# Prune phase: row-block pruning and row sums divided over the Vector, GpSimd and Scalar engines

A Trainium2 kernel in raw Bass, reviewed for correctness before it was run.

## The reference

~~~python
import numpy as np
import jax
import jax.numpy as jnp
def _softmax(x, axis=-1):
    return jax.nn.softmax(x, axis=axis)
def _gelu(x):
    return jax.nn.gelu(x, approximate=True)
def _silu(x):
    return jax.nn.silu(x)
def _sigmoid(x):
    return jax.nn.sigmoid(x)
def _layernorm(x, axis=-1, eps=1e-05):
    m = jnp.mean(x, axis=axis, keepdims=True)
    v = jnp.var(x, axis=axis, keepdims=True)
    return (x - m) / jnp.sqrt(v + eps)
def _scatter_add(tgt, idx, src, axis=0):
    return tgt.at[idx].add(src)
def _segment_sum(src, seg, n):
    return jax.ops.segment_sum(src, seg, n)
kernel_name = 'mk_adj_resnorm_d4_adj_r2_c8e243'
def setup_inputs(seed: int=0):
    np.random.seed(seed)
    _w = jnp.asarray
    def _rec_inputs():
        import jax
        import jax.numpy as jnp
        _gk = jax.random.key(seed)
        x = -0.000929 + 1 * jax.random.normal(jax.random.fold_in(_gk, 1), (4096, 64), jnp.float32)
        _a = jax.random.bernoulli(jax.random.fold_in(_gk, 2), 0.000976562, (4096, 4096))
        _a = jnp.logical_or(_a, jnp.swapaxes(_a, -1, -2))
        _a = jnp.logical_or(_a, jnp.eye(4096, dtype=bool))
        _af = _a.astype(jnp.float32)
        _af = _af * jax.random.uniform(jax.random.fold_in(_gk, 3), (4096, 4096), jnp.float32, 0.05, 1)
        adj = _af
        return (x, adj)
    x, adj = _rec_inputs()
    def _L0_gnn_setup():
        import jax, jax.numpy as jnp
        import numpy as np
        N = 8192
        F_IN = 64
        F_OUT = 64
        key = jax.random.key(seed)
        k1, k2, k3 = jax.random.split(key, 3)
        inp = jax.random.normal(k1, (N, F_IN), dtype=jnp.float32)
        adj = jax.random.uniform(k2, (N, N), dtype=jnp.float32)
        limit = np.sqrt(6.0 / (F_IN + F_OUT)).astype(np.float32)
        W = jax.random.uniform(k3, (F_IN, F_OUT), dtype=jnp.float32, minval=-limit, maxval=limit)
        b = jnp.zeros((F_OUT,), dtype=jnp.float32)
        return {'input': inp, 'adj': adj, 'W': W, 'b': b}
    _L0_gnn_all = _L0_gnn_setup()
    _L0_gnn_in = {k: v for k, v in _L0_gnn_all.items() if k in ('W', 'b')}
    del _L0_gnn_all
    def _L1_gnn_setup():
        import jax, jax.numpy as jnp
        import numpy as np
        N = 8192
        D_IN = 64
        D_OUT = 64
        EDGE_P = 0.002
        key = jax.random.key(seed)
        kx, ka, kw = jax.random.split(key, 3)
        X = jax.random.normal(kx, (N, D_IN), dtype=jnp.float32)
        adj = (jax.random.uniform(ka, (N, N)) < EDGE_P).astype(jnp.float32)
        W = jax.random.normal(kw, (D_OUT, 2 * D_IN), dtype=jnp.float32) * (1.0 / np.sqrt(2 * D_IN))
        return {'X': X, 'adj': adj, 'W': W}
    _L1_gnn_all = _L1_gnn_setup()
    _L1_gnn_in = {k: v for k, v in _L1_gnn_all.items() if k in ('W',)}
    del _L1_gnn_all
    def _L2_gnn_setup():
        import jax, jax.numpy as jnp
        import numpy as np
        N = 2048
        D = 64
        NUM_LAYERS = 2
        THETA0 = 0.000244
        THETA_MAX = 0.0003
        LAM = 0.1
        TAU = 1.0
        EPS = 1e-06
        H_DENSITY = 0.005
        def _safe_norm(x, axis):
            return jnp.sqrt(jnp.maximum(jnp.sum(x * x, axis=axis), 1e-16))
        def _layer(x, H, W, Theta, Wq, bq, Wv, bv, iteration):
            scale = D ** (-0.5)
            theta_base = THETA0 + (1.0 - np.exp(-LAM * iteration)) * (THETA_MAX - THETA0)
            th_comp = theta_base
            th_edge = min(theta_base, 0.8)
            th_node = min(theta_base, 0.7)
            structural = _safe_norm(x @ W, axis=1)
            Q = x @ Wq + bq
            V = x @ Wv + bv
            edge_feat = H.T @ V
            att = Q @ edge_feat.T * scale * H
            att = jax.nn.softmax(att, axis=1)
            att_scores = att.mean(axis=0)
            importance = 0.5 * structural + 0.5 * att_scores
            comp_scores = jax.nn.softmax(importance / TAU)
            comp_mask = comp_scores >= th_comp
            x_comp = x * comp_mask[:, None]
            nrm = jnp.maximum(_safe_norm(x_comp, axis=1), 1e-08)
            xn = x_comp / nrm[:, None]
            cos = xn @ xn.T
            edge_scores = jax.nn.softmax(cos * H / TAU, axis=1)
            edge_mask = (edge_scores >= th_edge) & comp_mask[:, None]
            H_pruned = H * edge_mask
            connectivity = H_pruned.sum(axis=1)
            feat_mag = _safe_norm(x_comp, axis=1)
            node_scores = jax.nn.softmax(connectivity * feat_mag / TAU)
            connected = (H_pruned * edge_mask).sum(axis=1) > 0
            node_mask = (node_scores >= th_node) & connected
            x_final = x_comp * node_mask[:, None]
            vdeg = jnp.maximum(H_pruned.sum(axis=1), EPS)
            edeg = jnp.maximum(H_pruned.sum(axis=0), EPS)
            dv_isqrt = 1.0 / jnp.sqrt(vdeg)
            de_inv = 1.0 / edeg
            transformed = x_final @ W
            agg = H_pruned.T * dv_isqrt[None, :] @ transformed
            agg = agg * de_inv[:, None]
            msg = dv_isqrt[:, None] * (H_pruned @ agg)
            msg = msg @ Theta
            return jax.nn.relu(msg)
        key = jax.random.key(seed)
        ks = jax.random.split(key, 8)
        xav = 0.125
        X = jax.random.normal(ks[0], (N, D), jnp.float32) * 0.05
        W = jax.random.normal(ks[1], (D, D), jnp.float32) * xav
        Theta = jax.random.normal(ks[2], (D, D), jnp.float32) * xav
        Wq = jax.random.normal(ks[3], (D, D), jnp.float32) * xav
        bq = jnp.zeros((D,), jnp.float32)
        Wv = jax.random.normal(ks[4], (D, D), jnp.float32) * xav
        bv = jnp.zeros((D,), jnp.float32)
        H = (jax.random.uniform(ks[7], (N, N)) < H_DENSITY).astype(jnp.float32)
        return {'X': X, 'W': W, 'Theta': Theta, 'Wq': Wq, 'bq': bq, 'Wv': Wv, 'bv': bv, 'H': H}
    _L2_gnn_all = _L2_gnn_setup()
    _L2_gnn_in = {k: v for k, v in _L2_gnn_all.items() if k in ('W', 'Theta', 'Wq', 'bq', 'Wv', 'bv')}
    del _L2_gnn_all
    def _L3_gnn_setup():
        import jax, jax.numpy as jnp
        import numpy as np
        N, D_IN, D_OUT = (4096, 64, 64)
        MAX_NEIGH = 100
        DECAY = 0.5
        key = jax.random.key(seed)
        k1, k2, k3, k4 = jax.random.split(key, 4)
        stdv = 1.0 / np.sqrt(D_OUT)
        inputs = {'input': jax.random.normal(k1, (N, D_IN), dtype=jnp.float32), 'adj': jax.random.randint(k2, (N, N), 0, 2).astype(jnp.float32), 'weight': jax.random.uniform(k3, (D_IN, D_OUT), minval=-stdv, maxval=stdv, dtype=jnp.float32), 'bias': jax.random.uniform(k4, (D_OUT,), minval=-stdv, maxval=stdv, dtype=jnp.float32)}
        return inputs
    _L3_gnn_all = _L3_gnn_setup()
    _L3_gnn_in = {k: v for k, v in _L3_gnn_all.items() if k in ('weight', 'bias')}
    del _L3_gnn_all
    return {'x': x, 'adj': adj, 'L0_gnn_W': _L0_gnn_in['W'], 'L0_gnn_b': _L0_gnn_in['b'], 'L1_gnn_W': _L1_gnn_in['W'], 'L2_gnn_W': _L2_gnn_in['W'], 'L2_gnn_Theta': _L2_gnn_in['Theta'], 'L2_gnn_Wq': _L2_gnn_in['Wq'], 'L2_gnn_bq': _L2_gnn_in['bq'], 'L2_gnn_Wv': _L2_gnn_in['Wv'], 'L2_gnn_bv': _L2_gnn_in['bv'], 'L3_gnn_weight': _L3_gnn_in['weight'], 'L3_gnn_bias': _L3_gnn_in['bias']}
def reference(x, adj, L0_gnn_W, L0_gnn_b, L1_gnn_W, L2_gnn_W, L2_gnn_Theta, L2_gnn_Wq, L2_gnn_bq, L2_gnn_Wv, L2_gnn_bv, L3_gnn_weight, L3_gnn_bias):
    import jax
    import jax.numpy as jnp
    def _L0_gnn_ref(input, adj, W, b):
        import jax, jax.numpy as jnp
        import numpy as np
        N = 8192
        F_IN = 64
        F_OUT = 64
        h = input @ W
        out = adj @ h + b
        return out
    def _L1_gnn_ref(X, adj, W):
        import jax, jax.numpy as jnp
        import numpy as np
        N = 8192
        D_IN = 64
        D_OUT = 64
        EDGE_P = 0.002
        deg = jnp.sum(adj, axis=1, keepdims=True)
        nb_agg = adj @ X / jnp.maximum(deg, 1.0)
        X_cat = jnp.concatenate([X, nb_agg], axis=1)
        out = X_cat @ W.T
        return jax.nn.relu(out)
    def _L2_gnn_ref(X, W, Theta, Wq, bq, Wv, bv, H):
        import jax, jax.numpy as jnp
        import numpy as np
        N = 2048
        D = 64
        NUM_LAYERS = 2
        THETA0 = 0.000244
        THETA_MAX = 0.0003
        LAM = 0.1
        TAU = 1.0
        EPS = 1e-06
        H_DENSITY = 0.005
        def _safe_norm(x, axis):
            return jnp.sqrt(jnp.maximum(jnp.sum(x * x, axis=axis), 1e-16))
        def _layer(x, H, W, Theta, Wq, bq, Wv, bv, iteration):
            scale = D ** (-0.5)
            theta_base = THETA0 + (1.0 - np.exp(-LAM * iteration)) * (THETA_MAX - THETA0)
            th_comp = theta_base
            th_edge = min(theta_base, 0.8)
            th_node = min(theta_base, 0.7)
            structural = _safe_norm(x @ W, axis=1)
            Q = x @ Wq + bq
            V = x @ Wv + bv
            edge_feat = H.T @ V
            att = Q @ edge_feat.T * scale * H
            att = jax.nn.softmax(att, axis=1)
            att_scores = att.mean(axis=0)
            importance = 0.5 * structural + 0.5 * att_scores
            comp_scores = jax.nn.softmax(importance / TAU)
            comp_mask = comp_scores >= th_comp
            x_comp = x * comp_mask[:, None]
            nrm = jnp.maximum(_safe_norm(x_comp, axis=1), 1e-08)
            xn = x_comp / nrm[:, None]
            cos = xn @ xn.T
            edge_scores = jax.nn.softmax(cos * H / TAU, axis=1)
            edge_mask = (edge_scores >= th_edge) & comp_mask[:, None]
            H_pruned = H * edge_mask
            connectivity = H_pruned.sum(axis=1)
            feat_mag = _safe_norm(x_comp, axis=1)
            node_scores = jax.nn.softmax(connectivity * feat_mag / TAU)
            connected = (H_pruned * edge_mask).sum(axis=1) > 0
            node_mask = (node_scores >= th_node) & connected
            x_final = x_comp * node_mask[:, None]
            vdeg = jnp.maximum(H_pruned.sum(axis=1), EPS)
            edeg = jnp.maximum(H_pruned.sum(axis=0), EPS)
            dv_isqrt = 1.0 / jnp.sqrt(vdeg)
            de_inv = 1.0 / edeg
            transformed = x_final @ W
            agg = H_pruned.T * dv_isqrt[None, :] @ transformed
            agg = agg * de_inv[:, None]
            msg = dv_isqrt[:, None] * (H_pruned @ agg)
            msg = msg @ Theta
            return jax.nn.relu(msg)
        x = X
        for it in range(NUM_LAYERS):
            x = _layer(x, H, W, Theta, Wq, bq, Wv, bv, it)
        return x
    def _L3_gnn_ref(input, adj, weight, bias):
        import jax, jax.numpy as jnp
        import numpy as np
        N, D_IN, D_OUT = (4096, 64, 64)
        MAX_NEIGH = 100
        DECAY = 0.5
        support = input @ weight
        mask = (adj != 0).astype(support.dtype)
        rank = jnp.cumsum(mask, axis=1)
        deg = rank[:, -1:]
        k = jnp.minimum(deg, float(MAX_NEIGH))
        pos = rank - (deg - k)
        w = mask * jnp.where(pos > 0, DECAY ** (k - pos), 0.0)
        out = w @ support + bias
        return out
    x = _layernorm(x + _L0_gnn_ref(x, adj, L0_gnn_W, L0_gnn_b), axis=-1)
    x = _layernorm(x + _L1_gnn_ref(x, adj, L1_gnn_W), axis=-1)
    x = _layernorm(x + _L2_gnn_ref(x, L2_gnn_W, L2_gnn_Theta, L2_gnn_Wq, L2_gnn_bq, L2_gnn_Wv, L2_gnn_bv, adj), axis=-1)
    x = _layernorm(x + _L3_gnn_ref(x, adj, L3_gnn_weight, L3_gnn_bias), axis=-1)
    return x
_drawn_inputs = setup_inputs
def setup_inputs(seed=0):
    import zlib
    import numpy as np
    out = dict(_drawn_inputs(seed))
    spreads = {'L0_gnn_b': (0.0, 0.1), 'L2_gnn_bq': (0.0, 0.1), 'L2_gnn_bv': (0.0, 0.1)}
    factors = {}
    for name, (base, spread) in spreads.items():
        noise = np.random.default_rng([zlib.crc32(name.encode()), seed]).standard_normal(out[name].shape)
        drawn = base * np.exp(spread * noise) if base else spread * noise
        out[name] = jnp.asarray(drawn.astype(out[name].dtype))
    for name, factor in factors.items():
        out[name] = (out[name] * factor).astype(out[name].dtype)
    return out
~~~

## The kernel before

This version passed the check below.

Parts that the change does not touch are left out, as marked.

~~~python
import concourse.bass as bass
from concourse import mybir
from contextlib import ExitStack, contextmanager
import numpy as np
F32 = mybir.dt.float32
BF16 = mybir.dt.bfloat16
I32 = mybir.dt.int32
ALU = mybir.AluOpType
ACT = mybir.ActivationFunctionType
AX = mybir.AxisListType
P = 128
N = 4096
F = 64
NB = N // P
HALF = N // 2
HB = NB // 2
BANK = 512
LN_EPS = 1e-5
DEG_EPS = 1e-6
NORM_FLOOR = 1e-16
FEAT_FLOOR = 1e-8
NEG_HUGE = -3.0e38
REFUSE = 1.0e30
MAX_NEIGH = 100
ONE_EXPONENT = 2 ** 23
NOT_EDGE = 2 * MAX_NEIGH
THETAS = [0.000244 + (1.0 - float(np.exp(-0.1 * it))) * (0.0003 - 0.000244) for it in range(2)]
class Step:
    def __init__(self, n, k, it, unroll, seq):
        self.n, self.k, self.it, self.unroll, self.seq = n, k, it, unroll, seq
        self.block = seq[n] if it is None else n + (seq[k] - k)
    def back(self, by):
        return Step(self.n - by, self.k - by, self.it, self.unroll, self.seq)
    def turn(self, slots, resident=0):
        before = len([m for m in range(resident, self.k) if (self.k - m) % slots == 0])
        return before if self.it is None else self.it * (self.unroll // slots) + before
def row_blocks(e, unroll, lead, body, seq=range(32)):
    groups = (NB - lead) // unroll
    assert lead + groups * unroll == NB
# ... lines 40 to 42 left out
    with e.Fori(0, groups) as it:
        for u in range(unroll):
            body(Step(it * unroll + (lead + u), lead + u, it, unroll, seq))
def last_step(n, seq=range(32)):
    return Step(n, n, None, 1, seq)
def wait(e, sem, value):
# ... lines 49 to 51 left out
def build(nc, d):
    ctx = ExitStack()
    with ctx:
        def sb(name, shape, dt=F32):
            return ctx.enter_context(nc.sbuf_tensor(name, shape, dt))
        ps = ctx.enter_context(nc.psum_tensor("ps", [P, 8, BANK], F32))
# ... lines 58 to 102 left out
        Hp = nc.dram_tensor("pruned", (NB, P, N), F32, kind="Internal").ap()
# ... lines 104 to 107 left out
        def phase(name, ahead=()):
            made = list(ahead)
            def sem(n):
                s = nc.alloc_semaphore(f"{name}_{n}")
# ... lines 112 to 117 left out
        def loads_ahead(name):
            return [nc.alloc_semaphore(f"{name}_row_block_loaded{s}") for s in range(4)]
# ... lines 120 to 131 left out
        def pairs(a):
            return a.rearrange("p (c h) f -> p c (h f)", h=2)
        def project(dst, srcT, w, parts=None, before=lambda k: None):
            for c in range(HB):
                if c % 4 == 0:
# ... lines 137 to 140 left out
            return last
        def fold(src, dst, parts=None, before=lambda k: None):
            for c in range(HB):
                if c % 4 == 0:
# ... lines 145 to 171 left out
        QB = NB // 4
# ... lines 173 to 226 left out
        def accumulate(block, sem, matrix_b, column_sums, moved_ready, banks_free, side={}, scalar_side={},
                       seq=range(NB), slots=(0, 1, 2, 3, 4, 5), resident=0, issued=0, loaded=(), lead=8, bank=0):
            SL = len(slots)
# ... lines 230 to 234 left out
            def _(sp):
                def body(t):
                    if t.k < max(resident, issued):
                        return
# ... lines 239 to 244 left out
            def _(act):
                act.wait_ge(*moved_ready)
                def body(t):
                    wait(act, used, t.n - (SL - 1))
                    nc.scalar.activation(stage[:, t.k % SL, :], natural_block(moved, t.block), ACT.Copy)\
# ... lines 250 to 254 left out
            def _(pe):
                pe.wait_ge(*banks_free)
                for b in range(4):
                    for h in range(2):
                        nc.tensor.matmul(ps[F * h:F * h + F, bank + b, :], zeros_b[:, 0:F], zeros_b[:, :],
                                         start=True, stop=False, skip_group_check=True)
                def body(t):
                    src = slot[slots[t.k % SL]]
                    if t.k >= resident:
# ... lines 264 to 283 left out
            def _(dve):
                def body(t):
                    src = slot[slots[t.k % SL]]
                    if t.k >= resident:
# ... lines 288 to 291 left out
                    else:
                        nc.vector.tensor_tensor(spare_block, src, spare_block, ALU.add).then_inc(added, 1)
                row_blocks(dve, SL, lead, body, seq)
        def edge_pass(block, sem, src, src_ready, begun=()):
# ... lines 296 to 302 left out
            def _(pe):
                fold(src, fold4b, fold_ready, before=lambda k: pe.wait_ge(*src_ready[k]))
                project(nat4, curT, wv, v_ready, before=lambda k: pe.wait_ge(fold_taken, k + 1))
            @block.scalar
            def _(act):
# ... lines 308 to 311 left out
            def _(dve):
                v = nc.vector
                do = Chain(dve, chain)
                for k in range(4):
                    dve.wait_ge(v_ready, k + 1)
                    v.tensor_tensor(part(moved, k), part(nat4, k), per_feature(bv, QB), ALU.add).then_inc(v_taken, 1)
                dve.wait_ge(xw_ready, 1)
                v.tensor_copy(xw[:, :, :], nat4).then_inc(xw_taken, 1)
# ... lines 320 to 333 left out
                do(v.reciprocal(st["rnorm"][:, :], st["norm"][:, :]))
                v.tensor_tensor(tmp[:, :, :], src[:, :, :], per_node(st["rnorm"]), ALU.mult).then_inc(xn_ready, 1)
                dve.wait_ge(xn_folded, 1)
                v.tensor_copy(accT[:, :], fold4).then_inc(xn_taken, 1)
# ... lines 338 to 372 left out
        with phase("l0") as (block, sem):
# ... lines 374 to 406 left out
            @block.gpsimd
            def _(pool):
                nc.gpsimd.memset(ident[:, :], 0.0).then_inc(ident_zero, 1)
                pool.wait_ge(ident_zero, 1)
                nc.gpsimd.affine_select(out=ident[:, :], in_=ident[:, :], compare_op=ALU.not_equal, fill=1.0,
                                        base=0, pattern=[[-1, P]], channel_multiplier=1).then_inc(ident_made, 1)
                nc.gpsimd.memset(after[:, :], 0.0).then_inc(order_zero, 1)
                pool.wait_ge(order_zero, 1)
                nc.gpsimd.affine_select(out=after[:, :], in_=after[:, :], compare_op=ALU.is_ge, fill=1.0,
                                        base=0, pattern=[[1, P]], channel_multiplier=-1).then_inc(order_made, 1)
# ... lines 417 to 452 left out
        with phase("l1") as (block, sem):
# ... lines 454 to 467 left out
            def _(dve):
                v = nc.vector
                do = Chain(dve, chain)
                for b in range(4):
                    c = slice(BANK * b, BANK * b + BANK)
                    v.scalar_tensor_tensor(out=accT[:, c], in0=fold4[:, c], scalar=b0[:, :], in1=curT[:, c],
                                           op0=ALU.add, op1=ALU.add).then_inc(acc_taken, 1)
                norm.variances(dve, do)
                norm.scale(dve, do, moved, nat4, x_made)
# ... lines 477 to 524 left out
        def global_softmax_vector(dve, do, sems):
# ... lines 526 to 532 left out
            do(v.tensor_scalar(st["score"][:, :], st["score"][:, :], gl["grec"][:, :], None, ALU.mult))
        def global_softmax_pool(pool, sems):
            pool.wait_ge(sems["part_max"], 1)
            nc.gpsimd.partition_all_reduce(gl["gmaxall"][:, :], gl["gmax"][:, :], P,
                                           bass.bass_isa.ReduceOp.max).then_inc(sems["all_max"], 1)
            pool.wait_ge(sems["part_sum"], 1)
            nc.gpsimd.partition_all_reduce(gl["gsumall"][:, :], gl["gsum"][:, :], P,
                                           bass.bass_isa.ReduceOp.add).then_inc(sems["all_sum"], 1)
        def global_softmax_scalar(act, sems):
            act.wait_ge(sems["bias_ready"], 1)
            nc.scalar.activation(st["score"][:, :], st["score"][:, :], ACT.Exp, bias=gl["gneg"][:, :],
                                 accum_out=gl["gsum"][:, :]).then_inc(sems["part_sum"], 1)
        SOFT = ("part_max", "all_max", "bias_ready", "part_sum", "all_sum")
        SL3 = 3
        CHUNK = 2 * BANK
        NC = N // CHUNK
# ... lines 549 to 566 left out
        def add_column_sums(w, src):
# ... lines 568 to 571 left out
            return last
        def weighted_scores(dve, t, block_in, seen, scores_ready, chunk_used, max_ready, between=None):
            s = t.k % SL3
            for c in range(NC):
                slot = (NC * t.k + c) % SL3
                if between and c == NC - 1:
                    between()
                dve.wait_ge(scores_ready, t.n * NC + (c + 1))
                dve.sem_inc(seen, 1)
                cols = slice(CHUNK * c, CHUNK * c + CHUNK)
                nc.vector.tensor_tensor_reduce(
                    out=prod[s][:, cols], in0=ps[:, 2 * slot:2 * slot + 2, :].rearrange("p a b -> p (a b)"),
                    in1=block_in[:, cols], scale=1.0, scalar=NEG_HUGE, op0=ALU.mult, op1=ALU.max,
                    accum_out=mx4[:, s, c:c + 1]).then_inc(chunk_used, 1)
            dve.wait_ge(chunk_used, t.n * NC + NC)
            nc.vector.tensor_reduce(negmax[:, s:s + 1], mx4[:, s, :], AX.X, ALU.max, negate=True)\
                .then_inc(max_ready, 1)
        def exponentials(act, t, max_ready, exp_done):
            s = t.k % SL3
            act.wait_ge(max_ready, t.n + 1)
            nc.scalar.activation(prod[s], prod[s], ACT.Exp, bias=negmax[:, s:s + 1],
                                 accum_out=zsum[:, s:s + 1]).then_inc(exp_done, 1)
        for it in range(2):
            th = THETAS[it]
            last_it = it == 1
            with phase(f"i{it}_attend") as (block, sem):
                loaded = [sem(f"block_loaded{s}") for s in range(SL3)]
                scores_ready, chunk_used, max_ready = sem("scores_ready"), sem("chunk_used"), sem("max_ready")
                seen = sem("scores_seen")
                exp_done, rz_ready, summed = sem("exp_done"), sem("rz_ready"), sem("block_summed")
                edge_low, edge_high = sem("edge_low_taken"), sem("edge_high_taken")
                seq = [30, 31, 26, 27, 28, 29, *range(26)]
                R, LEAD = 3, 8
# ... lines 605 to 613 left out
                def _(sp):
                    def body(t):
                        if t.k >= R:
                            sp.wait_ge(chunk_used, t.n * NC - (SL3 - 1) * NC)
                            sp.dma_start(held[t.k % SL3], adj_b[t.block]).then_inc(loaded[t.k % SL3], 16)
                    row_blocks(sp, 3, LEAD, body, seq)
                @block.tensor
                def _(pe):
                    def column_sum(t):
                        s = t.k % SL3
                        pe.wait_ge(rz_ready, t.n + 1)
                        add_column_sums(rz[:, s:s + 1], prod[s]).then_inc(summed, 1)
                    def body(t):
                        score_products(pe, t, scores_ready, chunk_used, q2,
                                       ((edge_low, 1), (edge_low, 2), (edge_high, 1), (edge_high, 2)))
                        if t.n == 0:
                            column_sums_begin()
                        if t.n >= 2:
                            column_sum(t.back(2))
                    for n in range(NB):
                        body(last_step(n, seq))
                    column_sum(last_step(NB - 2, seq))
                    column_sum(last_step(NB - 1, seq))
                @block.vector
                def _(dve):
                    def reciprocal(t):
                        s = t.k % SL3
                        dve.wait_ge(exp_done, t.n + 1)
                        nc.vector.reciprocal(rz[:, s:s + 1], zsum[:, s:s + 1]).then_inc(rz_ready, 1)
                    def body(t):
                        if t.k >= R:
                            dve.wait_ge(loaded[t.k % SL3], 16 * (t.turn(SL3, R) + 1))
                        wait(dve, summed, t.n - 2)
                        weighted_scores(dve, t, held[t.k % SL3], seen, scores_ready, chunk_used, max_ready,
                                        (lambda: reciprocal(t.back(1))) if t.k >= 1 else None)
                    row_blocks(dve, 3, LEAD, body, seq)
                    reciprocal(last_step(NB - 1, seq))
                @block.scalar
                def _(act):
                    row_blocks(act, 3, LEAD, lambda t: exponentials(act, t, max_ready, exp_done), seq)
            with phase(f"i{it}_prune") as (block, sem):
                rows_taken, att_ready, chain = sem("rows_taken"), sem("att_ready"), sem("dve_step")
# ... lines 656 to 658 left out
                def _(act):
                    take_rows(nc.scalar.copy, 6, (0, 1), rows_taken)
                    global_softmax_scalar(act, comp_sems)
                @block.gpsimd
                def _(pool):
                    global_softmax_pool(pool, comp_sems)
                @block.tensor
                def _(pe):
                    pe.wait_ge(rows_taken, 4)
                    rows_to_columns(0).then_inc(att_ready, 1)
                    pe.wait_ge(comp_ready, 1)
                    for c in range(HB):
                        for h in range(2):
                            b = 2 * c + h
                            last = nc.tensor.matmul(fold4b[F * h:F * h + F, P * c:P * c + P],
                                                    comp_b[:, b:b + 1].to_broadcast([P, F]), ident_b[:, :],
                                                    start=True, stop=True)
                        if c % 4 == 3:
                            last.then_inc(mask_ready, 1)
                @block.vector
                def _(dve):
                    v = nc.vector
                    do = Chain(dve, chain)
                    take_rows(v.tensor_copy, 6, (2, 3), rows_taken)
                    do(v.tensor_scalar(st["score"][:, :], st["struct"][:, :], 0.5, None, ALU.mult))
                    dve.wait_ge(att_ready, 1)
                    do(v.tensor_scalar(st["mean"][:, :], columns(0), 0.5 / N, None, ALU.mult))
                    do(v.tensor_tensor(st["score"][:, :], st["mean"][:, :], st["score"][:, :], ALU.add))
                    global_softmax_vector(dve, do, comp_sems)
                    do(v.tensor_scalar(st["comp"][:, :], st["score"][:, :], th, None, ALU.is_ge))
                    v.tensor_copy(comp_b[:, :], st["comp"][:, :]).then_inc(comp_ready, 1)
                    do(v.tensor_scalar(st["refuse"][:, :], st["comp"][:, :], -REFUSE, REFUSE, ALU.mult, ALU.add))
                    do(v.tensor_tensor(st["feat"][:, :], st["norm"][:, :], st["comp"][:, :], ALU.mult))
                    do(v.tensor_scalar(st["feat"][:, :], st["feat"][:, :], FEAT_FLOOR, None, ALU.max))
                    for k in range(4):
                        dve.wait_ge(mask_ready, k + 1)
                        v.tensor_tensor(bank_of(edgeT, k), bank_of(fold4b, k), bank_of(accT, k), ALU.mult)\
                            .then_inc(masked, 1)
                loaded = [sem(f"block_loaded{s}") for s in range(SL3)]
                stored = [sem(f"block_stored{s}") for s in range(SL3)]
                scores_ready, chunk_used, max_ready = sem("scores_ready"), sem("chunk_used"), sem("max_ready")
                seen = sem("scores_seen")
                exp_done, cut_ready, pruned = sem("exp_done"), sem("cut_ready"), sem("pruned")
                seq = [23, 24, 25, 26, 27, 28, 29, 30, 31, *range(23)]
                R, LEAD = 3, 11
                summed, rows_ready, deg_ready, inverse_ready, copies_ready, copies_taken = (
                    sem(n) for n in ("block_summed", "edge_sums_taken", "edge_sums_ready", "edge_inverse_ready",
                                     "inverse_copied", "inverse_taken"))
                moved_ready, deg_floor, deg_root = sem("moved_ready"), sem("deg_floor"), sem("deg_root")
                node_chain = sem("node_step")
                node_sems = {n: sem("node_" + n) for n in SOFT}
                chunk_loaded = [sem(f"chunk_loaded{s}") for s in range(3)]
                gathered, turned, aggT_taken, agg_turned, agg_scaled, scattered = (
                    sem(n) for n in ("gathered", "turned", "gathered_taken", "aggregate_turned",
                                     "aggregate_scaled", "scattered"))
                msg_taken, out_ready, out_taken = sem("msg_taken"), sem("out_ready"), sem("out_taken")
                next_ahead = loads_ahead("l3" if last_it else f"i{it + 1}_edge")
                norm = LayerNorm(sem) if last_it else None
                chunk_slot = [spare_block, slot[6], slot[7]]
                groups, CH = 8, 4
                by_place = accT[:, :].rearrange("p (m q r) -> p q m r", q=4, r=32)
                turned_pair = [stream[:, 2 * y:2 * y + 2, :].rearrange("p s n -> p (s n)") for y in range(3)]
                def first_row(c):
                    return (24 + 8 * c) % NB
                def place(n):
                    return (n + 8) % NB
                def buffer(t):
                    if t.k < R:
                        return held[(t.k + 2) % SL3]
                    return spare_block if t.k == R else held[(t.k + 1) % SL3]
                @block.sync
                def _(sp):
                    def store(t):
                        s = t.k % SL3
                        sp.wait_ge(pruned, t.n + 1)
                        sp.dma_start(Hp[t.block], prod[s]).then_inc(stored[s], 16)
                    def load(t):
                        sp.dma_start(buffer(t), adj_b[t.block]).then_inc(loaded[t.k % SL3], 16)
                    def body(t):
                        if t.k >= SL3:
                            store(t.back(SL3))
                        if t.k in (3, 4, 5):
                            load(Step(t.n + 1, t.k + 1, None, 3, seq))
                        if t.k >= 7:
                            load(t)
                    load(Step(3, 3, None, 3, seq))
                    row_blocks(sp, 3, LEAD + 3, body, seq)
                    def load_chunk(x):
                        g, c = divmod(x, CH)
                        rows_c = slice(first_row(c), first_row(c) + 8)
                        sp.dma_start(chunk_slot[x % 3].rearrange("p (n j) -> p n j", n=8),
                                     Hp[rows_c].rearrange("n p j -> p n j")[:, :, BANK * g:BANK * g + BANK])\
                            .then_inc(chunk_loaded[x % 3], 16)
                    for s in range(SL3):
                        sp.wait_ge(stored[s], 16 * 3)
                    load_chunk(0)
                    store(last_step(NB - 3, seq))
                    for s, n in enumerate((6, 6, 5)):
                        sp.wait_ge(stored[s], 16 * n)
                    sp.wait_ge(scores_ready, NB * NC)
                    load_chunk(1)
                    store(last_step(NB - 2, seq))
                    for s, n in enumerate((9, 8, 8)):
                        sp.wait_ge(stored[s], 16 * n)
                    load_chunk(2)
                    store(last_step(NB - 1, seq))
                    for s in range(SL3):
                        sp.wait_ge(stored[s], 16 * len(range(s, NB, SL3)))
                    for x in range(3, groups * CH):
                        sp.wait_ge(gathered, x - 2)
                        sp.wait_ge(turned, x - 2)
                        load_chunk(x)
                    for done, slots_free in ((groups - 1, (2, 3)), (groups, (0, 1))):
                        sp.wait_ge(scattered, done)
                        for s in slots_free:
                            sp.dma_start(stream[:, s, :], adjT_b[NB - 1 - s] if last_it else adj_b[s]).then_inc(next_ahead[s], 16)
                @block.tensor
                def _(pe):
                    def column_sum(t):
                        pe.wait_ge(pruned, t.n + 1)
                        add_column_sums(ones[:, :], prod[t.k % SL3]).then_inc(summed, 1)
                    def body(t):
                        score_products(pe, t, scores_ready, chunk_used, x2,
                                       [(masked, c + 1) for c in range(NC)])
                        if t.n == 0:
                            column_sums_begin()
                        if t.n >= 2:
                            column_sum(t.back(2))
                    for n in range(NB):
                        body(last_step(n, seq))
                    column_sum(last_step(NB - 2, seq))
                    column_sum(last_step(NB - 1, seq))
                    pe.wait_ge(rows_ready, 4)
                    pe.wait_ge(chunk_used, NB * NC)
                    rows_to_columns(5).then_inc(deg_ready, 1)
                    pe.wait_ge(moved_ready, 1)
                    def gather(x):
                        g, c = divmod(x, CH)
                        src = chunk_slot[x % 3].rearrange("p (n j) -> p n j", n=8)
                        pe.wait_ge(chunk_loaded[x % 3], 16 * (x // 3 + 1))
                        if c == 0:
                            wait(pe, aggT_taken, g - 1)
                        if x == CH:
                            pe.wait_ge(copies_taken, 1)
                        for k in range(8):
                            h = k % 2
                            last = nc.tensor.matmul(ps[F * h:F * h + F, 4 + g % 2, :],
                                                    natural_block(moved, first_row(c) + k), src[:, k, :],
                                                    start=c == 0 and k < 2, stop=c == CH - 1 and k >= 6,
                                                    skip_group_check=True)
                        last.then_inc(gathered, 1)
                    def aggregate(g):
                        pe.wait_ge(aggT_taken, g + 1)
                        wait(pe, agg_scaled, 16 * g)
                        for b in range(16):
                            for q in range(4):
                                last = nc.tensor.matmul(
# ... lines 816 to 830 left out
                                                            stop=g == groups - 1 and b == 15, skip_group_check=True)
                        last.then_inc(scattered, 1)
                    for g in range(groups):
                        for c in range(CH):
                            gather(CH * g + c)
                            if c == 0 and g > 0:
                                scatter(g - 1)
                        if g == 0:
                            pe.wait_ge(inverse_ready, 1)
                            for q in range(4):
                                for o in range(4):
                                    last = nc.tensor.matmul(
                                        ps[32 * o:32 * o + 32, 5, P + NB * q:P + NB * q + NB],
                                        ident[:, 32 * q:32 * q + 32], st["var"][:, :], start=True, stop=True)
                            last.then_inc(copies_ready, 1)
                        aggregate(g)
                    scatter(groups - 1)
                    pe.wait_ge(msg_taken, 4)
                    for pair in ((0, 8), (24, 16)):
                        for k in range(8):
                            for n in pair:
                                h, m = divmod(place(n + k), 16)
                                last = nc.tensor.matmul(nat4b[:, n + k, :], accT[F * h:F * h + F, P * m:P * m + P],
                                                        theta[F * h:F * h + F, :], start=True, stop=True)
                        last.then_inc(out_ready, 1)
                @block.vector
                def _(dve):
                    def prune(t):
                        s = t.k % SL3
                        dve.wait_ge(exp_done, t.n + 1)
                        nc.vector.scalar_tensor_tensor(
                            out=cut[:, s:s + 1], in0=zsum[:, s:s + 1], scalar=th,
                            in1=st["refuse"][:, bass.ds(t.block, 1)], op0=ALU.mult, op1=ALU.add)\
                            .then_inc(cut_ready, 1)
                        dve.wait_ge(cut_ready, t.n + 1)
                        nc.vector.scalar_tensor_tensor(
                            out=prod[s], in0=prod[s], scalar=cut[:, s:s + 1], in1=buffer(t),
                            op0=ALU.is_ge, op1=ALU.mult,
                            accum_out=st["conn"][:, bass.ds(t.block, 1)]).then_inc(pruned, 1)
                    def body(t):
                        s = t.k % SL3
                        if t.k >= R:
                            dve.wait_ge(loaded[s], 16 * (t.turn(SL3, R) + 1))
                        wait(dve, stored[s], t.turn(SL3) * 16)
                        wait(dve, summed, t.n - 2)
                        weighted_scores(dve, t, buffer(t), seen, scores_ready, chunk_used, max_ready)
                        if t.k == 0:
                            prune(t)
                        if t.k >= 2:
                            prune(t.back(1))
                    row_blocks(dve, 3, LEAD, body, seq)
                    prune(last_step(NB - 1, seq))
                    dve.wait_ge(pruned, NB)
                @block.scalar
                def _(act):
                    row_blocks(act, 3, LEAD, lambda t: exponentials(act, t, max_ready, exp_done), seq)
                @block.scalar
                def _(act):
                    act.wait_ge(summed, NB)
                    take_rows(nc.scalar.copy, 6, (0, 1), rows_ready)
                    global_softmax_scalar(act, node_sems)
                    act.wait_ge(deg_floor, 1)
                    nc.scalar.activation(st["dv"][:, :], st["dv"][:, :], ACT.Sqrt).then_inc(deg_root, 1)
                    for g in range(groups):
                        act.wait_ge(gathered, CH * g + CH)
                        nc.scalar.copy(aggT[g % 2], ps[:, 4 + g % 2, :]).then_inc(aggT_taken, 1)
                        if g == 0:
                            act.wait_ge(copies_ready, 1)
                            nc.scalar.copy(inverse[:, :, :], ps[:, 5, P:2 * P].rearrange("p (q a) -> p a q", q=4))\
                                .then_inc(copies_taken, 1)
                            act.wait_ge(copies_taken, 1)
                        wait(act, scattered, g - 1)
                        for b in range(16):
                            if b % 8 == 0:
                                act.wait_ge(agg_turned, 2 * g + b // 8 + 1)
                            nc.scalar.activation(agg[g % 2][:, b, :], ps[:, 6 + b // 8, F * (b % 8):F * (b % 8) + F],
                                                 ACT.Copy, scale=inverse[:, slot_of_column_block(4 * g + b // 4), b % 4:b % 4 + 1])\
                                .then_inc(agg_scaled, 1)
                    act.wait_ge(scattered, groups)
                    for q in (0, 1):
                        nc.scalar.copy(by_place[:, q], ps[:, q, :].rearrange("p (m r) -> p m r", r=32))                            .then_inc(msg_taken, 1)
                    if last_it:
                        for k in range(4):
                            act.wait_ge(norm.centred, k + 1)
                            nc.scalar.activation(part(tmp, k), part(res, k), ACT.Square).then_inc(norm.squared, 1)
                @block.gpsimd
                def _(pool):
                    global_softmax_pool(pool, node_sems)
                @block.vector
                def _(dve):
                    v = nc.vector
                    do = Chain(dve, node_chain)
                    def turn(x):
# ... lines 924 to 927 left out
                        v.transpose(turned_pair[y % 3][:, N * (x % 2):N * (x % 2) + N], chunk_slot[x % 3])\
                            .then_inc(turned, 1)
                    v.tensor_scalar(st["dv"][:, :], st["conn"][:, :], DEG_EPS, None, ALU.max).then_inc(deg_floor, 1)
                    do(v.tensor_tensor(st["score"][:, :], st["conn"][:, :], st["feat"][:, :], ALU.mult))
                    v.reduce_max(gl["gmax"][:, :], st["score"][:, :], AX.X).then_inc(node_sems["part_max"], 1)
                    dve.wait_ge(summed, NB)
                    take_rows(v.tensor_copy, 6, (2, 3), rows_ready)
                    dve.wait_ge(node_sems["all_max"], 1)
                    v.tensor_scalar(gl["gneg"][:, :], gl["gmaxall"][:, :], -1.0, None, ALU.mult)\
                        .then_inc(node_sems["bias_ready"], 1)
                    dve.wait_ge(deg_root, 1)
# ... lines 939 to 943 left out
                    do(v.reciprocal(gl["grec"][:, :], gl["gsumall"][:, :]))
                    do(v.tensor_scalar(st["score"][:, :], st["score"][:, :], gl["grec"][:, :], None, ALU.mult))
                    do(v.scalar_tensor_tensor(out=st["node"][:, :], in0=st["score"][:, :], scalar=th,
                                              in1=st["comp"][:, :], op0=ALU.is_ge, op1=ALU.mult))
                    do(v.scalar_tensor_tensor(out=st["node"][:, :], in0=st["conn"][:, :], scalar=0.0,
                                              in1=st["node"][:, :], op0=ALU.is_gt, op1=ALU.mult))
                    do(v.tensor_tensor(st["node"][:, :], st["node"][:, :], st["dv"][:, :], ALU.mult))
                    v.tensor_tensor(moved[:, :, :], xw[:, :, :], per_node(st["node"]), ALU.mult)\
                        .then_inc(moved_ready, 1)
                    for x in range(groups * CH):
# ... lines 954 to 957 left out
                    for i, ks in enumerate(((0, 1), (3, 2))):
                        dve.wait_ge(out_ready, i + 1)
                        for k in ks:
                            v.scalar_tensor_tensor(out=part(cur, k), in0=part(nat4b, k), scalar=0.0,
                                                   in1=per_node_part(st["dv"], k), op0=ALU.max, op1=ALU.mult)\
                                .then_inc(out_taken, 1)
                    dve.wait_ge(out_taken, 4)
                    if last_it:
                        do(v.tensor_tensor(res[:, :, :], res[:, :, :], cur[:, :, :], ALU.add))
                        norm.centre(do, res)
                        norm.variances(dve, do)
# ... lines 969 to 975 left out
        with phase("l3", next_ahead) as (block, sem):
# ... lines 977 to 981 left out
            acc_taken, out_made, out_stored = sem("acc_taken"), sem("out_made"), sem("out_stored")
            norm, out_norm = LayerNorm(sem), LayerNorm(lambda n: sem("out_" + n))
            SL, LATER = 4, 4
            loaded = next_ahead
# ... lines 986 to 998 left out
            def _(dve):
# ... lines 1000 to 1002 left out
                for n in range(NB):
# ... lines 1004 to 1007 left out
                    else:
                        dve.wait_ge(counted, n)
                        v.scalar_tensor_tensor(out=later[n % LATER], in0=stream[:, n % SL, :], scalar=0.0,
                                               in1=later[(n - 1) % LATER], op0=ALU.not_equal, op1=ALU.add)\
                            .then_inc(counted, 1)
                dve.wait_ge(summed, NB)
                for b in range(4):
                    c = slice(BANK * b, BANK * b + BANK)
                    v.scalar_tensor_tensor(out=accT[:, c], in0=fold4b[:, c], scalar=b3[:, :], in1=curT[:, c],
                                           op0=ALU.add, op1=ALU.add).then_inc(acc_taken, 1)
                out_norm.variances(dve, do)
                out_norm.scale(dve, do, cur, nat4, out_made)
            @block.tensor
            def _(pe):
# ... lines 1022 to 1026 left out
                def count(g):
# ... lines 1028 to 1039 left out
                    last.then_inc(count_ready, 1)
                def add(g):
                    n, q = divmod(g, NC)
                    for h in range(2):
# ... lines 1044 to 1074 left out
def kernel(**inputs):
# ... lines 1076 to 1091 left out
    d = {n: nc.dram_tensor(f"in_{n}", a.shape, F32, kind="ExternalInput").ap() for n, a in arrays.items()}
    d["out"] = nc.dram_tensor("out", (P, NB, F), F32, kind="ExternalOutput").ap()
# ... lines 1094 to 1097 left out
~~~

## The change

The Vector engine limits the prune phase, because it both weights the scores and thresholds every row block. The change leaves it the first 3072 columns of the thresholding. GpSimd gets the last 1024 columns, as a compare followed by a multiply. The Scalar engine sums those 1024 columns with an accumulating copy into `st["mean"]`, and the two partial row sums are added once after the loop.

~~~diff
--- before.py
+++ after.py
@@ -697,9 +697,14 @@
                 loaded = [sem(f"block_loaded{s}") for s in range(SL3)]
                 stored = [sem(f"block_stored{s}") for s in range(SL3)]
                 scores_ready, chunk_used, max_ready = sem("scores_ready"), sem("chunk_used"), sem("max_ready")
                 seen = sem("scores_seen")
-                exp_done, cut_ready, pruned = sem("exp_done"), sem("cut_ready"), sem("pruned")
+                exp_done, cut_ready = sem("exp_done"), sem("cut_ready")
+                conn_right, conn_ready = st["mean"], sem("row_sums_added")
+                kept_right, right_summed = sem("right_columns_kept"), sem("right_columns_summed")
+                pruned, pruned_right = sem("left_columns_pruned"), sem("right_columns_pruned")
+                LEFT = 3 * CHUNK
+                unused = rows
                 seq = [23, 24, 25, 26, 27, 28, 29, 30, 31, *range(23)]
                 R, LEAD = 3, 11
                 summed, rows_ready, deg_ready, inverse_ready, copies_ready, copies_taken = (
                     sem(n) for n in ("block_summed", "edge_sums_taken", "edge_sums_ready", "edge_inverse_ready",
@@ -730,8 +735,9 @@
                 def _(sp):
                     def store(t):
                         s = t.k % SL3
                         sp.wait_ge(pruned, t.n + 1)
+                        sp.wait_ge(pruned_right, t.n + 1)
                         sp.dma_start(Hp[t.block], prod[s]).then_inc(stored[s], 16)
                     def load(t):
                         sp.dma_start(buffer(t), adj_b[t.block]).then_inc(loaded[t.k % SL3], 16)
                     def body(t):
@@ -775,8 +781,9 @@
                 @block.tensor
                 def _(pe):
                     def column_sum(t):
                         pe.wait_ge(pruned, t.n + 1)
+                        pe.wait_ge(pruned_right, t.n + 1)
                         add_column_sums(ones[:, :], prod[t.k % SL3]).then_inc(summed, 1)
                     def body(t):
                         score_products(pe, t, scores_ready, chunk_used, x2,
                                        [(masked, c + 1) for c in range(NC)])
@@ -863,10 +870,10 @@
                             in1=st["refuse"][:, bass.ds(t.block, 1)], op0=ALU.mult, op1=ALU.add)\
                             .then_inc(cut_ready, 1)
                         dve.wait_ge(cut_ready, t.n + 1)
                         nc.vector.scalar_tensor_tensor(
-                            out=prod[s], in0=prod[s], scalar=cut[:, s:s + 1], in1=buffer(t),
-                            op0=ALU.is_ge, op1=ALU.mult,
+                            out=prod[s][:, 0:LEFT], in0=prod[s][:, 0:LEFT], scalar=cut[:, s:s + 1],
+                            in1=buffer(t)[:, 0:LEFT], op0=ALU.is_ge, op1=ALU.mult,
                             accum_out=st["conn"][:, bass.ds(t.block, 1)]).then_inc(pruned, 1)
                     def body(t):
                         s = t.k % SL3
                         if t.k >= R:
@@ -880,11 +887,37 @@
                             prune(t.back(1))
                     row_blocks(dve, 3, LEAD, body, seq)
                     prune(last_step(NB - 1, seq))
                     dve.wait_ge(pruned, NB)
+                    dve.wait_ge(right_summed, NB)
+                    v = nc.vector
+                    v.tensor_tensor(st["conn"][:, :], st["conn"][:, :], conn_right[:, :], ALU.add)\
+                        .then_inc(conn_ready, 1)
+                    dve.wait_ge(conn_ready, 1)
+                @block.gpsimd
+                def _(pool):
+                    def body(t):
+                        s = t.k % SL3
+                        right = prod[s][:, LEFT:N]
+                        pool.wait_ge(cut_ready, t.n + 1)
+                        nc.gpsimd.tensor_scalar(right, right, cut[:, s:s + 1], None, ALU.is_ge).then_inc(kept_right, 1)
+                        pool.wait_ge(kept_right, t.n + 1)
+                        nc.gpsimd.tensor_tensor(right, right, buffer(t)[:, LEFT:N], ALU.mult)\
+                            .then_inc(pruned_right, 1)
+                    for n in range(NB):
+                        body(last_step(n, seq))
                 @block.scalar
                 def _(act):
-                    row_blocks(act, 3, LEAD, lambda t: exponentials(act, t, max_ready, exp_done), seq)
+                    def sum_right(t):
+                        act.wait_ge(pruned_right, t.n + 1)
+                        nc.scalar.activation(unused[:, :], prod[t.k % SL3][:, LEFT:N], ACT.Copy,
+                                             accum_out=conn_right[:, bass.ds(t.block, 1)]).then_inc(right_summed, 1)
+                    def body(t):
+                        exponentials(act, t, max_ready, exp_done)
+                        if t.k >= 1:
+                            sum_right(t.back(1))
+                    row_blocks(act, 3, LEAD, body, seq)
+                    sum_right(last_step(NB - 1, seq))
                 @block.scalar
                 def _(act):
                     act.wait_ge(summed, NB)
                     take_rows(nc.scalar.copy, 6, (0, 1), rows_ready)
~~~

## The check

The check is the build for the chip, then a run in the instruction-level simulator with its race detector on. The run must end, and the outputs must be finite and agree with the reference within bounds. The ways it can end:

A. it passes
B. a data race: two accesses to the same memory (SBUF, PSUM or DRAM) that nothing orders, a PSUM bank conflict among them
C. a semaphore race: a wait that different increments can meet, or an increment or clear that is not ordered with a wait and can change what the wait sees
D. deadlock or hang: instructions wait on each other for ever, whether the build finds the cycle, the simulator stops, or the run times out
E. NaN or inf turns up in an output or on the way
F. wrong values: finite, but they differ from the reference by more than the check allows
G. a read of memory that was never written or still holds another tile's data, or an access out of bounds
H. the build refuses the kernel: no space, an operand or instruction that the hardware rules do not allow, or a check of the builder such as low-precision accumulation
I. the chip stops the program with an error

## The review, before the run

**Reuse of `prod[s]`, the riskiest place.** The right quarter of `prod[s]` has a new reader, Scalar's `sum_right`: `prod[t.k % SL3][:, LEFT:N]`. The next writer is the Vector engine, three steps later. Chunk c=3 of `weighted_scores` writes columns 3072:4096 of the same slot.

Before that write, Vector waits on four things:
- `loaded[s]`, which comes from a DMA.
- `stored[s]`, which comes from SP after `pruned` and `pruned_right`.
- `summed >= t.n - 2`, which comes from PE after `pruned` and `pruned_right`.
- `scores_ready`, which comes from PE; PE's own `chunk_used` wait is on Vector.

None of these passes through Scalar's `sum_right`. The `right_summed` semaphore is waited on only after the loop, with `dve.wait_ge(right_summed, NB)`.

The other Scalar-to-Vector signal is `exp_done`. Scalar's order is exp(0), exp(1), sum(0), exp(2), sum(1), exp(3), and so on. Vector's order is weigh(0), prune(0), weigh(1), weigh(2), prune(1), weigh(3).

When weigh(3) overwrites `prod[0]`, the last `exp_done` wait was prune(1)'s, for value 2. That covers exp(1), which Scalar issues just before sum(0). The wait for 3, which would put exp(2) and so sum(0) behind it, is in prune(2), after weigh(3). The same holds for every t >= 3: Vector knows exp(t-2), while sum(t-3) follows it. So the write and the read are unordered.

By duration the read probably ends well before: it takes about a microsecond, and Vector spends several microseconds per step. Values would then come out right, but a detector that follows semaphore order should report the pair. A wait on `right_summed >= t.n - 2` beside the `summed` wait is missing.

**`unused = rows`.** Every `sum_right` writes the same scratch on one engine with no wait between. Scalar's later `take_rows` also follows without waiting for the last one. This is write after write on an in-order queue, so it is less suspicious. Vector's `take_rows` comes after `right_summed` reaches 32. The shape fits if `rows` is 1024 wide: two banks in four quadrants hold 4096 sums.

**`held` and `spare_block`.** SP's `load(t)` follows `store(t-3)`, which now waits for both `pruned` and `pruned_right`. The early loads at k = 3, 4, 5 fill the buffers of steps 0, 1, 2, whose stores are waited first. Safe.

**GpSimd inputs.** The `cut_ready` wait carries Vector's earlier `exp_done` and `loaded` waits. The in-place compare and multiply are separated by `kept_right`. Safe.

**`cut[:, s]`.** It is rewritten by prune(t+3) in body t+4, after `summed >= t+2`. That implies `pruned_right` for step t. Safe.

**Column sums and stores.** Both wait for the two pruned semaphores. Safe.

**`st["mean"]`.** Its attention use ends in the Vector chain before the first cut. The final add waits for 32 sums, and `conn_ready` orders the later reads. Safe.

**Later reuse of stream memory by `turned_pair`.** The transposes follow the final `right_summed` wait. Safe.

**Counts and hangs.** `pruned_right`, `kept_right` and `right_summed` each reach 32. sum(t-1) needs prune(t-1), which needs exp(t-1), already issued by Scalar. There is no cycle. Each new semaphore is incremented by one engine.

**Indices.** `t.back(1)` at k=11 gives seq[10]-10 = -9, the same offset as in the loop, so the block number is right. GpSimd's unrolled k = n agrees modulo 3.

**Numerics and legality.** The same threshold and multiplication apply. Only the row-sum order changes. GpSimd touches SBUF only.

Least trusted: the reuse of the last quarter of `prod[s]` by `weighted_scores` against `sum_right`.

A 0.14, B 0.74, C 0.03, D 0.02, E 0.01, F 0.02, G 0.01, H 0.03, I 0.00

Forecast: B.

## The result

The version failed with a data race.

~~~text
RaceCondition: Single-core race (core 0)
WRITE(rows) without proper synchronization with prior op WRITE(rows) which is Activation instruction #180, but this WRITE is only synchronized with Activation instructions through #179.
Prior Instruction I-6563 : ACT Activation wait:S[i0_prune_right_columns_pruned]>=1 out=[dt.float32@rows_set:[[1024, 128], [1, 1024]], dt.float32@mean_set+23:[[32, 128], [1, 1]]] in=[dt.float32@stream_set+15360:[[24576, 128], [1, 1024]], 0, 1, 0] func=ActivationFunctionType.Copy  update:S[i0_prune_right_columns_summed]++1
Current Instruction I-6567 : ACT Activation wait:S[i0_prune_right_columns_pruned]>=2 out=[dt.float32@rows_set:[[1024, 128], [1, 1024]], dt.float32@mean_set+24:[[32, 128], [1, 1]]] in=[dt.float32@stream_set+19456:[[24576, 128], [1, 1024]], 0, 1, 0] func=ActivationFunctionType.Copy  update:S[i0_prune_right_columns_summed]++1
~~~

## The repair

A later version passed the same check. Against the failing version:

~~~diff
--- before.py
+++ after.py
@@ -697,19 +697,19 @@
                 loaded = [sem(f"block_loaded{s}") for s in range(SL3)]
                 stored = [sem(f"block_stored{s}") for s in range(SL3)]
                 scores_ready, chunk_used, max_ready = sem("scores_ready"), sem("chunk_used"), sem("max_ready")
                 seen = sem("scores_seen")
                 exp_done, cut_ready = sem("exp_done"), sem("cut_ready")
                 conn_right, conn_ready = st["mean"], sem("row_sums_added")
                 kept_right, right_summed = sem("right_columns_kept"), sem("right_columns_summed")
                 pruned, pruned_right = sem("left_columns_pruned"), sem("right_columns_pruned")
                 LEFT = 3 * CHUNK
-                unused = rows
+                unused = moved[:, 0:16, :].rearrange("p n f -> p (n f)")
                 seq = [23, 24, 25, 26, 27, 28, 29, 30, 31, *range(23)]
                 R, LEAD = 3, 11
                 summed, rows_ready, deg_ready, inverse_ready, copies_ready, copies_taken = (
                     sem(n) for n in ("block_summed", "edge_sums_taken", "edge_sums_ready", "edge_inverse_ready",
                                      "inverse_copied", "inverse_taken"))
                 moved_ready, deg_floor, deg_root = sem("moved_ready"), sem("deg_floor"), sem("deg_root")
                 node_chain = sem("node_step")
                 node_sems = {n: sem("node_" + n) for n in SOFT}
                 chunk_loaded = [sem(f"chunk_loaded{s}") for s in range(3)]
@@ -874,18 +874,19 @@
                             out=prod[s][:, 0:LEFT], in0=prod[s][:, 0:LEFT], scalar=cut[:, s:s + 1],
                             in1=buffer(t)[:, 0:LEFT], op0=ALU.is_ge, op1=ALU.mult,
                             accum_out=st["conn"][:, bass.ds(t.block, 1)]).then_inc(pruned, 1)
                     def body(t):
                         s = t.k % SL3
                         if t.k >= R:
                             dve.wait_ge(loaded[s], 16 * (t.turn(SL3, R) + 1))
                         wait(dve, stored[s], t.turn(SL3) * 16)
                         wait(dve, summed, t.n - 2)
+                        wait(dve, right_summed, t.n - 2)
                         weighted_scores(dve, t, buffer(t), seen, scores_ready, chunk_used, max_ready)
                         if t.k == 0:
                             prune(t)
                         if t.k >= 2:
                             prune(t.back(1))
                     row_blocks(dve, 3, LEAD, body, seq)
                     prune(last_step(NB - 1, seq))
                     dve.wait_ge(pruned, NB)
                     dve.wait_ge(right_summed, NB)
@@ -903,19 +904,20 @@
                         pool.wait_ge(kept_right, t.n + 1)
                         nc.gpsimd.tensor_tensor(right, right, buffer(t)[:, LEFT:N], ALU.mult)\
                             .then_inc(pruned_right, 1)
                     for n in range(NB):
                         body(last_step(n, seq))
                 @block.scalar
                 def _(act):
                     def sum_right(t):
                         act.wait_ge(pruned_right, t.n + 1)
-                        nc.scalar.activation(unused[:, :], prod[t.k % SL3][:, LEFT:N], ACT.Copy,
+                        wait(act, right_summed, t.n)
+                        nc.scalar.activation(unused, prod[t.k % SL3][:, LEFT:N], ACT.Copy,
                                              accum_out=conn_right[:, bass.ds(t.block, 1)]).then_inc(right_summed, 1)
                     def body(t):
                         exponentials(act, t, max_ready, exp_done)
                         if t.k >= 1:
                             sum_right(t.back(1))
                     row_blocks(act, 3, LEAD, body, seq)
                     sum_right(last_step(NB - 1, seq))
                 @block.scalar
                 def _(act):
~~~

## Which parts matter

Each of these was run through the same check:

- only the part of the repair at lines 706 to 706 (from `unused = rows`) of the failing version: failed with a data race ("RaceCondition: Single-core race (core 0) / WRITE(moved) without proper synchronization with prior op WRITE(moved) which is Activation instruction #180, but this WRITE is only synchronized with Activation instructions through #179. / Prior Instruction I-6563 : ACT Activation wait:S[i0_prune_right_columns_pruned]>=1 out=[dt.float32@moved_set:[[2048, 128], [1, 1024]], dt.float32@mean_set+23:[[32, 128], [1, 1]]] in=[dt.float32@stream_set+15360:[[24576, 128], [1, 1024]], 0, 1, 0] func=ActivationFunctionType.Copy  update:S[i0_prune_right_columns_summed]++1")
- only the part of the repair at lines 883 to 883 (from `weighted_scores(dve, t, buffer(t), seen, scores_ready, chunk_used, max`) of the failing version: failed with a data race, as before
- the repair without its part at lines 883 to 883 (from `weighted_scores(dve, t, buffer(t), seen, scores_ready, chunk_used, max`) of the failing version: failed with a data race ("RaceCondition: Single-core race (core 0) / WRITE(stream) without proper synchronization with prior op READ(stream) which is Activation instruction #180, but this WRITE is only synchronized with Activation instructions through #179. / Prior Instruction I-6563 : ACT Activation wait:S[i0_prune_right_columns_pruned]>=1 out=[dt.float32@moved_set:[[2048, 128], [1, 1024]], dt.float32@mean_set+23:[[32, 128], [1, 1]]] in=[dt.float32@stream_set+15360:[[24576, 128], [1, 1024]], 0, 1, 0] func=ActivationFunctionType.Copy  update:S[i0_prune_right_columns_summed]++1")
- the repair without its part at lines 912 to 912 (from `nc.scalar.activation(unused[:, :], prod[t.k % SL3][:, LEFT:N], ACT.Cop`) of the failing version: failed with a data race ("RaceCondition: Single-core race (core 0) / WRITE(moved) without proper synchronization with prior op WRITE(moved) which is Activation instruction #180, but this WRITE is only synchronized with Activation instructions through #179. / Prior Instruction I-6574 : ACT Activation wait:S[i0_prune_right_columns_pruned]>=1 out=[dt.float32@moved_set:[[2048, 128], [1, 1024]], dt.float32@mean_set+23:[[32, 128], [1, 1]]] in=[dt.float32@stream_set+15360:[[24576, 128], [1, 1024]], 0, 1, 0] func=ActivationFunctionType.Copy  update:S[i0_prune_right_columns_summed]++1")

## Why

The reported pair is two writes by the Scalar engine into one scratch buffer. The change sets `unused = rows`, and every `sum_right` writes that whole buffer: `nc.scalar.activation(unused[:, :], prod[t.k % SL3][:, LEFT:N], ACT.Copy,`. Only the accumulator is wanted; the 1024-column main output is discarded, but it is still a write.

The prior instruction writes `mean_set+23`, and `seq[0]` is 23, so it is the sum of step 0. The current one writes `mean_set+24`, and `seq[1]` is 24, so it is the sum of step 1.

The Scalar engine issues exp(0), exp(1), sum(0), exp(2), sum(1). What sum(1) knows comes from `act.wait_ge(pruned_right, t.n + 1)` with value 2. That leads back through GpSimd's `cut_ready` wait to the Vector engine's prune(1), which had waited for `exp_done` of 2. This is exp(1), the instruction just before sum(0).

It fits the message exactly: the prior write is #180 and the known progress ends at #179. No wait covers sum(0) itself, because `right_summed` is waited on only after the loop. The detector does not accept the engine's issue order as completion.

A second race stands behind this one. When chunk 3 of `weighted_scores` at step 3 overwrites the right quarter of `prod[0]`, nothing orders it after sum(0)'s read. `stored[s]` and `summed` follow `pruned_right`, which precedes the read, and the latest `exp_done` seen is 2.

The runs of parts separate the repair's lines:

- `wait(act, right_summed, t.n)` removes the reported race. At step 1 it waits for sum(0). Without it a pair with the same earlier sum is reported on `moved`.
- `wait(dve, right_summed, t.n - 2)` removes the second race. At step 3 it waits for one finished sum before slot 0 is rewritten. Without it the tool reports WRITE(stream) against the READ(stream) of step 0's sum. With it alone, the check fails as before.
- `unused = moved[:, 0:16, :].rearrange("p n f -> p (n f)")` alone does not help. The same race appears on the new buffer.

Both waits add real ordering. The Vector wait protects data that is used. The Scalar wait orders writes that this loop never reads, so it satisfies the rule without changing a wanted value among the sums themselves.

The repair without the move to `moved` was not run, so whether the move is needed is not settled. One reason is visible. After the loop the Scalar engine goes on to `take_rows(nc.scalar.copy, 6, (0, 1), rows_ready)` after waiting only for `summed`, which does not cover the last sum. If that copy writes `rows`, the same kind of pair would arise; the body of `take_rows` is not printed. The next printed writer of `moved` in this phase is the Vector engine's `moved` product, after `dve.wait_ge(right_summed, NB)`.

## On a chip

The reported pair by itself would probably do no harm, since the discarded copies overwrite each other and the Trainium skill's page "PSUM — Partial Sum Buffer" says the ScalarE queue is strict FIFO. The second race could do harm: the engines run independently (the Trainium skill, "Trainium Architecture — The Big Picture"), so the Vector engine could overwrite the quarter before the Scalar engine has summed it and give a wrong row sum. Whether real timing ever allows that is not shown.

## The review in hindsight

The letter is right, and the step that decided it was real. The review traced weigh(3) against sum(0), found that the last `exp_done` value seen was 2, and concluded "A wait on `right_summed >= t.n - 2` beside the `summed` wait is missing." The repair adds that wait, and the run without it reports a write of `stream` against this read.

It was not the race the tool reported first. The review saw that pair, "Every `sum_right` writes the same scratch on one engine with no wait between", and then set it aside with "This is write after write on an in-order queue, so it is less suspicious". That assumed that issue order counts as ordering.

The code argues against the assumption. The kernel makes engines wait on their own increments: GpSimd on `kept_right`, the Vector engine on `cut_ready`, the Scalar engine on `copies_taken`, each time before reading what it wrote. The wait added at the place the review named would have left the check failing, as the run with that part alone shows.

## What to carry to other kernels

When an engine is added as a reader of a rotating buffer, find the wait by which the next writer learns that this reader has finished. A semaphore raised by the data's producer, or by another reader, does not by itself tell it.

A discarded output is still a write: off the Tensor engine, one scratch buffer written on every trip needs a wait or an explicit drain that covers the previous trip's completion, even on one engine, to pass such a detector, and moving the scratch elsewhere does not remove the pair. A detector that stops at its first race can hide a second, so check every buffer of the new instruction.
